# A change to a kernel

A Trainium2 kernel in raw Bass. Each change is traced through the code before it is run; then its result is given, and at the end why.

## The inputs

The reference program's inputs, by name, type and shape:

~~~text
L0_attn_hidden_states: float32 [2, 1024, 256]
L0_attn_Wqkv_w: float32 [4096, 256]
L0_attn_Wqkv_b: float32 [4096]
L0_attn_lambda_q1: float32 [128]
L0_attn_lambda_k1: float32 [128]
L0_attn_lambda_q2: float32 [128]
L0_attn_lambda_k2: float32 [128]
L0_attn_subln_w: float32 [256]
L0_attn_out_w: float32 [256, 2048]
L0_attn_out_b: float32 [256]
L0_ffn_W1: float32 [1024, 256]
L0_ffn_W2: float32 [256, 1024]
L0_ffn_W3: float32 [1024, 256]
L1_attn_Wq: float32 [256, 256]
L1_attn_bq: float32 [256]
L1_attn_Wk: float32 [256, 256]
L1_attn_bk: float32 [256]
L1_attn_Wv: float32 [256, 256]
L1_attn_bv: float32 [256]
L1_attn_Wo: float32 [256, 256]
L1_attn_bo: float32 [256]
L1_ffn_w12: float32 [8, 256, 256]
L1_ffn_w3: float32 [8, 256, 128]
L1_ffn_router_w: float32 [8, 256]
L1_ffn_expert_bias: float32 [8]
L1_ffn_sw1: float32 [1024, 256]
L1_ffn_sw2: float32 [1024, 256]
L1_ffn_sw3: float32 [256, 1024]
~~~

## The kernel

This version passes the check below. Parts that the changes do not touch are left out, as marked.

~~~python
from contextlib import ExitStack
import numpy as np
import concourse.bass as bass
from concourse import mybir
F32 = mybir.dt.float32
F32R = mybir.dt.float32r
BF16 = mybir.dt.bfloat16
ACT = mybir.ActivationFunctionType
ALU = mybir.AluOpType
AX = mybir.AxisListType
P = 128
B, T, HID = 2, 1024, 256
NT = T // P
KC = HID // P
HALF = 512
EPS = 1e-5
D0 = 128
GROUPS0 = 4
HEADS0 = 8
E0 = 2 * D0
LAMBDA_INIT = float(0.8 - 0.6 * np.exp(-0.3 * 1))
SCALE0 = float(D0 ** -0.5)
PROJ0 = 2 * D0 + 2 * 2 * D0 + E0
UNITS0 = 12
SPLIT_STEPS = (4, 5, 7, 12)
V_STEPS = 4
STEPS0 = 2 * NT
HEADS1, D1 = 16, 16
GROUPS1 = 4
SLOT1 = 64
PIECES1 = 12
MAX_ROW = 32
SCALE1 = float(D1 ** -0.5)
CH_F0, CH_SHARED, CH_ROUTED = 8, 8, 8
EXPERTS = 8
CHUNKS = CH_F0 + CH_SHARED + CH_ROUTED
QUAD = 4
FFN_COLS = 2 * KC * P + HID
def build(nc, d):
    with ExitStack() as ctx:
        program(nc, d, ctx)
def program(nc, d, ctx):
    def sem(name):
        return ctx.enter_context(nc.semaphore(name))
    def sb(name, shape, dt=F32, scope=ctx):
        return scope.enter_context(nc.sbuf_tensor(name, shape, dt))
    ps = [ctx.enter_context(nc.psum_tensor(f"ps{i}", [P, 2 * HALF], F32)) for i in range(4)]
    ring = [ps[0][:, 0:HALF], ps[0][:, HALF:], ps[1][:, 0:HALF], ps[1][:, HALF:]]
    xt_bank = [ps[2][:, 0:HALF], ps[2][:, HALF:], ps[3][:, 0:HALF], ps[3][:, HALF:]]
    X = sb("X", [P, NT, HID])
    XT_h = sb("XT_h", [P, KC, T], F32R)
    XT_l = sb("XT_l", [P, KC, T], F32R)
# ... lines 53 to 56 left out
    subln = sb("subln", [P, KC])
# ... lines 58 to 67 left out
    bva = sb("bva", [P, E0])
# ... lines 69 to 84 left out
    with ExitStack() as s:
        O = sb("O", [P, NT, 4, E0], F32, s)
# ... lines 87 to 93 left out
        V_h = sb("V_h", [P, NT, E0], F32R, s)
        V_l = sb("V_l", [P, NT, E0], F32R, s)
# ... lines 96 to 104 left out
        Wo_raw = sb("Wo_raw", [P, 4, HID], F32, s)
        Wo_h = sb("Wo_h", [P, 4, HID], F32R, s)
        Wo_l = sb("Wo_l", [P, 4, HID], F32R, s)
# ... lines 108 to 121 left out
    QS = sb("QS", [P, 4, T], F32R, s)
    nmax1_cols = sb("nmax1_cols", [P, NT, P], F32R, s)
    with ExitStack() as s:
# ... lines 125 to 132 left out
        LG = Hf[0]
# ... lines 134 to 142 left out
    with ExitStack() as s:
# ... lines 144 to 150 left out
        KS = sb("KS", [P, 2, T], F32R, s)
        PT = sb("PT", [P, PIECES1, HALF], F32, s)
# ... lines 153 to 164 left out
    wo_in = sem("wo_in")
# ... lines 166 to 191 left out
    pj_mm = sem("pj_mm")
    pj_hi = sem("pj_hi")
    pj_dve = sem("pj_dve")
    v_hi = sem("v_hi")
    v_lo = sem("v_lo")
# ... lines 197 to 209 left out
    wo_scaled = sem("wo_scaled")
    wo_hi = sem("wo_hi")
    wo_lo = sem("wo_lo")
# ... lines 213 to 219 left out
    y_mm = sem("y_mm")
# ... lines 221 to 276 left out
    y1_mm = sem("y1_mm")
    def pass3(pe, out, a_h, a_l, b_h, b_l, start, stop, **kw):
        nc.tensor.matmul(out, a_h, b_h, start=start, stop=False, **kw)
        nc.tensor.matmul(out, a_h, b_l, start=False, stop=False, **kw)
        return nc.tensor.matmul(out, a_l, b_h, start=False, stop=stop, **kw)
    def tile(i, n=P):
        return slice(i * n, (i + 1) * n)
    def key_span(i):
        w = (i + 1) * P
        return [(a, min(max(w, a + 2 * P), a + HALF)) for a in range(0, w, HALF)]
    def tail0(last):
        u = [("u", i) for i in range(0 if last else UNITS0)]
        return [("t", STEPS0 - 2), *u[0:2], ("v", STEPS0 - 3), *u[2:4], ("t", STEPS0 - 1), ("v", STEPS0 - 2),
                *u[4:8], ("v", STEPS0 - 1), *u[8:]]
    def out0(s, late):
        t = 2 * (s - NT) + 1
        if s == NT - 1:
            return [("t", 0)] if late else []
        if not NT <= s < NT + NT // 2:
            return []
        return [("t", i) for i in (t + late,) if i < NT] + [("y", t - 1 + late)]
    def slot1(j, last):
        order = """t0 a0 uk0 t1 a1 uq0 t2 a2 zk0 t3 a3 zq0 n1 o0 uk1 t4 a4 t5 a5 uq1 v0 zk1 c0 t6 a6 zq1 n0 t7 a7
                   t8 a8 t9 a9 v1 t10 t11 a10 a11 v2 c1""".split()
        tokens = [(x.rstrip("0123456789"), int(x.lstrip("abcdefghijklmnopqrstuvwxyz"))) for x in order]
        dropped = set()
        if last and j == 3:
            dropped |= {("a", k) for k in range(PIECES1)} | {("n", 0)}
        if j % 2 == 1 or (last and j == 2):
            dropped |= {(k, h) for k in ("uk", "uq", "zk", "zq") for h in range(2)}
        if j == 0:
            dropped |= {("o", 0)}
        return [t for t in tokens if t not in dropped] + ([("end", 0)] if j == 3 else [])
# ... lines 310 to 312 left out
    def quads(eng, n, body):
        if n > 2:
            with eng.Fori(0, n - 1) as q:
                body(q, False)
        else:
            body(0, False)
        body(n - 1, True)
    def a_piece(k):
        i, a = (k, 0) if k < 4 else (4 + (k - 4) // 2, (k - 4) % 2 * HALF)
        z = min((i + 1) * P, a + HALF)
        return i, a, z, max(z, a + 2 * P)
    def t_piece(k):
        kb = k % 4 + (4 if k >= 8 else 0)
        half = 0 if k < 4 else HALF
        return kb, max(half, kb * P), half + HALF
    LN_B = 4 * NT
    UNITS_IT = UNITS0 + NT
    R_B = 20
    CONSTS = 9
    block = ctx.enter_context(nc.Block())
    @block.sync
    def _(sp):
        def load_wa(g):
            sp.dma_start(Wa_raw[:], d["wa"][g]).then_inc(wa_in, 16)
        def load_ba(g):
            sp.dma_start(ba[:], d["ba"][g]).then_inc(ba_in, 16)
            sp.dma_start(bva[:], d["bva"][g].partition_broadcast(P)).then_inc(ba_in, 16)
        def load_wb(g):
            sp.dma_start(Wb_raw[:], d["wb"][g]).then_inc(wb_in, 16)
        def load_bb(g):
            sp.dma_start(bb[:], d["bb"][g]).then_inc(bb_in, 16)
            sp.dma_start(alibi[:], d["alibi"][g]).then_inc(bb_in, 16)
        def load_chunk(b, c, j, down):
            cc = b * CHUNKS + c
            sp.wait_ge(fw_lo, cc + 1)
            sp.dma_start(Fw_raw[j % 2][:, 0:2 * KC * P], d["fa"][c]).then_inc(fw_in[j % 2], 16)
            sp.dma_start(Fw_raw[j % 2][:, 2 * KC * P:], down).then_inc(fw_in[j % 2], 16)
        def load_x(b):
            sp.dma_start(Xn[:], d["x"][b].rearrange("(t p) n -> p t n", p=P)).then_inc(x_in, 16)
# ... lines 352 to 409 left out
    def _(pe):
# ... lines 411 to 423 left out
        def wait_xt(b, k):
            pe.wait_ge(xt_lo, LN_B // 2 * b + 4 * k + 4)
        def project0(it, u):
            if u == 0:
                pe.wait_ge(wa_lo, 4 * it + 4)
            if u < UNITS0:
                if u >= 4:
                    pe.wait_ge(pj_dve, UNITS_IT * it + u - 3)
                w, n = tile(u // 2), tile(u % 2, HALF)
                for c in range(KC):
                    mm = pass3(pe, ring[u % 4], Wa_h[:, c, w], Wa_l[:, c, w], XT_h[:, c, n], XT_l[:, c, n],
                               c == 0, c == KC - 1)
            else:
                t, w = u - UNITS0, slice(UNITS0 // 2 * P, PROJ0)
                if t >= 2:
                    pe.wait_ge(pj_dve, UNITS_IT * it + u - 1)
                for c in range(KC):
                    mm = pass3(pe, ring[u % 2 * 2 + 1][:, 0:E0], XT_h[:, c, tile(t)], XT_l[:, c, tile(t)],
                               Wa_h[:, c, w], Wa_l[:, c, w], c == 0, c == KC - 1)
            mm.then_inc(pj_mm, 1)
        def out_transpose(it, t):
            pe.wait_ge(on_done, NT * it + t + 1)
            if t >= 1:
                pe.wait_ge(ot_lo, NT * it + t)
            for c in range(4):
                mm = nc.tensor.transpose(ps[3][:, HALF + c * P:HALF + (c + 1) * P], On[t % 2][:, c // 2, tile(c % 2)],
                                         ident[:])
            mm.then_inc(ot_ps, 1)
        def out_product(it, t):
            if t == 0:
                pe.wait_ge(wo_lo, it + 2)
            pe.wait_ge(ot_lo, NT * it + t + 1)
            for c in range(4):
                mm = pass3(pe, ring[t % 2 * 2 + 1][:, 0:HID], OT_h[t % 2][:, c, :], OT_l[t % 2][:, c, :], Wo_h[:, c, :],
                           Wo_l[:, c, :], c == 0, c == 3)
            mm.then_inc(y_mm, 1)
        def attn0_group(b, g, out, last):
            it = b * GROUPS0 + g
            def project_out(s, late):
                for kind, t in out0(s, late) if out else ():
                    if kind == "t":
                        out_transpose(it - 1, t)
                    else:
                        if t >= 2:
                            pe.wait_ge(y_added, 3 * NT * b + NT * (g - 1) + t - 1)
                        out_product(it - 1, t)
            def scores(n):
                h, i = n // NT, n % NT
                if out and n == NT + NT // 2:
                    pe.wait_ge(y_added, 3 * NT * b + NT * g)
                if n == 0:
                    pe.wait_ge(pj_dve, UNITS_IT * it + UNITS0)
                if n == V_STEPS:
                    pe.wait_ge(pj_dve, UNITS_IT * it + UNITS_IT)
                for m in range(2):
                    if n >= 1:
                        pe.wait_ge(exp_done[m], STEPS0 * it + n)
                    for a, z in key_span(i):
                        mm = pass3(pe, ps[m][:, a:z], Q_h[:, h, m, tile(i)], Q_l[:, h, m, tile(i)],
                                   K_h[:, m, a:z], K_l[:, m, a:z], True, True)
                    mm = nc.tensor.matmul(ps[m][:, tile(i)], ident_bf[:], mask_bf[:],
                                          start=False, stop=True, skip_group_check=True)
                    mm.then_inc(s_ready[m], 1)
            def weigh_values(n):
                i = n % NT
                if n < NT:
                    pe.wait_ge(v_lo, NT * it + n + 1)
                pe.wait_ge(pt_lo, STEPS0 * it + n + 1)
                if n >= 1:
                    pe.wait_ge(o_done, STEPS0 * it + n)
                for kb in range(i + 1):
                    mm = pass3(pe, ps[3][:, 0:E0], PT_h[n % 2][:, tile(kb)], PT_l[n % 2][:, tile(kb)], V_h[:, kb, :], V_l[:, kb, :],
                               kb == 0, kb == i)
                mm.then_inc(pv_done, 1)
            def transpose_p(n):
                pe.wait_ge(p_ready, STEPS0 * it + n + 1)
                if n >= 1:
                    pe.wait_ge(pt_lo, STEPS0 * it + n)
                for kb in range(n % NT + 1):
                    mm = nc.tensor.transpose(ps[2][:, tile(kb)], E1[n % 2][:, tile(kb)], ident[:])
                mm.then_inc(pt_ps, 1)
            for s in range(STEPS0):
                if s >= 2:
                    transpose_p(s - 2)
                scores(s)
                if s < V_STEPS:
                    project0(it, UNITS0 + 2 * s)
                    project0(it, UNITS0 + 2 * s + 1)
                project_out(s, 0)
                if s >= 3:
                    weigh_values(s - 3)
                project_out(s, 1)
            for kind, n in tail0(last):
                if kind == "u":
                    if n % 2 == 0 and n < 4:
                        pe.wait_ge(exp_done[n // 2], STEPS0 * it + STEPS0)
                    project0(it + 1, n)
                elif kind == "t":
                    transpose_p(n)
                else:
                    weigh_values(n)
        def attn0_out(b):
            it = b * GROUPS0 + GROUPS0 - 1
            out_transpose(it, 0)
            for t in range(NT):
                if t + 1 < NT:
                    out_transpose(it, t + 1)
                if t >= 2:
                    pe.wait_ge(z_done, LN_B * b + t - 1)
                out_product(it, t)
        def gate_up(b, c, j):
            cc = b * CHUNKS + c
            pe.wait_ge(fw_lo, cc + 3)
            for h in range(2):
                pe.wait_ge(gu_used, 2 * cc + h + 1)
                for k, ready in ((0, gate_mm), (1, up_mm)):
                    for kc in range(KC):
                        w, n = tile(k * KC + kc), tile(h, HALF)
                        mm = pass3(pe, ps[2 + h][:, tile(k, HALF)], Fw_h[j][:, w], Fw_l[j][:, w],
                                   XT_h[:, kc, n], XT_l[:, kc, n], kc == 0, kc == KC - 1)
                    mm.then_inc(ready, 1)
        def down(b, c, j):
            cc = b * CHUNKS + c
            w = slice(2 * KC * P, FFN_COLS)
            for t in range(NT):
                if t % 4 == 0:
                    pe.wait_ge(h_lo, 2 * cc + t // 4 + 5)
                mm = pass3(pe, ring[t // 2][:, tile(t % 2, HID)], H_h[j % 2][:, tile(t)], H_l[j % 2][:, tile(t)],
                           Fw_h[j][:, w], Fw_l[j][:, w], False, True, skip_group_check=True)
                if t in (1, 3, 5):
                    mm.then_inc(y_bank, 1)
            mm.then_inc(down_mm, 1)
        def ffn(b, layer, c0, chunks):
            def body(q, last):
                for j in range(QUAD):
                    c = q * QUAD + (c0 + j)
                    if not (last and j == QUAD - 1):
                        gate_up(b, c + 1, (j + 1) % QUAD)
                    if j == 0:
                        pe.wait_ge(y_zero, 2 * b + layer + 1)
                    down(b, c, j)
# ... lines 565 to 571 left out
        def values1(b, t):
            if t == 0:
                pe.wait_ge(wv_lo, b + 1)
                wait_xt(b, 2)
            if t >= 2:
                pe.wait_ge(v1_done, NT * b + t - 1)
            for c in range(KC):
                mm = pass3(pe, ring[2 + t % 2][:, 0:HID], XT_h[:, c, tile(t)], XT_l[:, c, tile(t)], Wv_h[:, 0, c, :],
                           Wv_l[:, 0, c, :], c == 0, c == KC - 1)
            mm.then_inc(v1_mm, 1)
# ... lines 582 to 595 left out
        def score_piece(H, j, k):
            if k == 0 and j % 2 == 0:
                pe.wait_ge(ks_done, H + 3)
                pe.wait_ge(qs_done, H + 3)
            pe.wait_ge(a_used, PIECES1 * H + k + 1)
            i, a, z, scored = a_piece(k)
            bank = ps[0][:, tile(k % 2, HALF)]
            mm = nc.tensor.matmul(bank[:, 0:scored - a], QS[:, j, tile(i)], KS[:, j // 2, a:scored], start=True, stop=True)
            if z == (i + 1) * P:
                mm = nc.tensor.matmul(bank[:, z - P - a:z - a], ident_bf[:], mask_bf[:], start=False, stop=True,
                                      skip_group_check=True)
            mm.then_inc(a_ready, 1)
        def max_rows(H, h):
            pe.wait_ge(nm_lo, 2 * H + h + 1)
            for i in range(4):
                mm = nc.tensor.transpose(ps[3][:, tile(i)], nmax1_cols[:, 4 * h + i, :].bitcast(F32), ident[:])
            mm.then_inc(nt_ps, 1)
        def attn1_group(b, g, last):
            it = b * GROUPS1 + g
            def score_piece_t(H, j, k):
                if k in (0, 4):
                    pe.wait_ge(n_done, 2 * H + (2 if k else 1))
                pe.wait_ge(t_used, PIECES1 * H + k + 1)
                kb, a, z = t_piece(k)
                bank, base = ps[1][:, tile(k % 2, HALF)], z - HALF
                n = min(a, z - 2 * P)
                mm = nc.tensor.matmul(bank[:, n - base:], KS[:, j // 2, tile(kb)], QS[:, j, n:z], start=True, stop=True)
                if a == kb * P:
                    mm = nc.tensor.matmul(bank[:, a - base:a - base + P], mask_bf[:], ident_bf[:], start=False, stop=True,
                                          skip_group_check=True)
                mm.then_inc(t_ready, 1)
            def weigh_values(H, j, rd):
                pe.wait_ge(t_used, PIECES1 * H + 4 * rd + 4 + 2)
                if rd == 0:
                    pe.wait_ge(vs_done, H + 1)
                if rd < 2:
                    pe.wait_ge(ots_done[rd], H + 1)
                for c in range(4):
                    kb, a, z = t_piece(4 * rd + c)
                    mm = nc.tensor.matmul(ps[2][32 * c:32 * c + 32, a:z], Vs[:, kb, j, :],
                                          PT[:, 4 * rd + c, a - (z - HALF):], start=rd < 2, stop=True,
                                          skip_group_check=rd == 2, tile_position=(0, 32 * c))
                mm.then_inc(pv1_done, 1)
            def output(H, pieces):
                pe.wait_ge(uk_full, pieces)
                for h in range(2):
                    pe.wait_ge(ots_done[h], H + 2)
                for t in range(NT):
                    mm = nc.tensor.matmul(ps[3][:, HALF + t * 32:HALF + t * 32 + 32], OTs[:, tile(t)], isum[:],
                                          start=True, stop=True)
                mm.then_inc(o_ps, 1)
            for j in range(4):
                H = it * 4 + j
# ... lines 649 to 739 left out
    def _(act):
        def x_parts(b, k):
            for j in range(NT // 2):
                act.wait_ge(xt_ps, LN_B // 2 * b + 4 * k + j + 1)
                nc.scalar.activation(XT_h[:, :, tile(j, 2 * P)], xt_bank[j].rearrange("p (c n) -> p c n", c=KC),
                                     ACT.Copy).then_inc(xt_hi, 1)
        def ln_sqrt(b, k):
            for h in range(2):
                act.wait_ge(ln_ag, LN_B * b + NT * k + 4 * h + 4)
                nc.scalar.activation(sd[:, tile(h, 4)], mv[:, tile(h, 4), 1], ACT.Sqrt, bias=eps_col[:]).then_inc(ln_sd, 1)
        def split_wa(it, i):
            if i == 0:
                act.wait_ge(wa_in, 16 * it + 16)
                q = slice(2 * D0, UNITS0 // 2 * D0)
                nc.scalar.mul(Wa_raw[:, :, q], Wa_raw[:, :, q], SCALE0).then_inc(wa_scaled, 1)
                act.wait_ge(wa_scaled, it + 1)
            part = (slice(None), i // 2, tile(i % 2, PROJ0 // 2))
            nc.scalar.copy(Wa_h[part], Wa_raw[part]).then_inc(wa_hi, 1)
        def scale_ba(it):
            act.wait_ge(ba_in, 32 * it + 32)
            nc.scalar.mul(ba[:, 2:6], ba[:, 2:6], SCALE0).then_inc(ba_scaled, 1)
            act.wait_ge(ba_scaled, it + 1)
        def take0(it, u):
            if u < UNITS0:
                act.wait_ge(pj_mm, UNITS_IT * it + u + 1)
                dst = K_h[:, u // 2, tile(u % 2, HALF)] if u < 4 else \
                    Q_h[:, (u - 4) // 4, (u - 4) // 2 % 2, tile(u % 2, HALF)]
                nc.scalar.activation(dst, ring[u % 4], ACT.Identity, bias=ba[:, u // 2:u // 2 + 1]).then_inc(pj_hi, 1)
        def out_root(it):
            act.wait_ge(or_var, it + 1)
            nc.scalar.activation(orms[:, 1], orms[:, 0], ACT.Sqrt).then_inc(or_act, 1)
        def out_high(it, t):
            if t >= 2:
                act.wait_ge(y_mm, NT * it + t - 1)
            act.wait_ge(ot_ps, NT * it + t + 1)
            nc.scalar.copy(OT_h[t % 2][:], ps[3][:, HALF:].rearrange("p (c n) -> p c n", c=4)).then_inc(ot_hi, 1)
        def attn0_group(b, g, out, last):
            it = b * GROUPS0 + g
            def project_out(s, late):
                for kind, t in out0(s, late) if out else ():
                    if kind == "t":
                        out_high(it - 1, t)
            def high(n):
                w = (n % NT + 1) * P
                act.wait_ge(pt_ps, STEPS0 * it + n + 1)
                if n >= 2:
                    act.wait_ge(pv_done, STEPS0 * it + n - 1)
                nc.scalar.copy(PT_h[n % 2][:, 0:w], ps[2][:, 0:w]).then_inc(pt_hi, 1)
            def squares(n):
                act.wait_ge(o_done, STEPS0 * it + n + 1)
                act.wait_ge(sq_done, STEPS0 * it + n + 1)
                nc.scalar.activation(sq_junk[:].unsqueeze(1), O[:, n % NT, bass.ds(g % 2 * 2 + n // NT, 1), :], ACT.Square,
                                     accum_out=ssq[:, bass.ds(g % 2 * STEPS0 + n, 1)]).then_inc(sq_done, 1)
            for s in range(STEPS0):
                if s >= 2:
                    high(s - 2)
                w = (s % NT + 1) * P
                for m, e in ((0, E1[s % 2]), (1, E2[s % 2])):
                    if m == 1:
                        project_out(s, 0)
                    act.wait_ge(nmax_ready[m], STEPS0 * it + s + 1)
                    nc.scalar.activation(e[:, 0:w], ps[m][:, 0:w], ACT.Exp, bias=nmax[:, s % 4, m:m + 1],
                                         accum_out=lsum[:, s % 4, m:m + 1]).then_inc(exp_done[m], 1)
                if s < V_STEPS:
                    for t in (2 * s, 2 * s + 1):
                        act.wait_ge(pj_dve, UNITS_IT * it + UNITS0 + t + 1)
                        nc.scalar.copy(V_h[:, t, :], O[:, t, bass.ds(g % 2 * 2 + 1, 1), :]).then_inc(v_hi, 1)
                if s >= 4:
                    squares(s - 4)
                if out and s == NT - 2:
                    out_root(it - 1)
                project_out(s, 1)
                if s in SPLIT_STEPS:
                    split_wa(it + 1, SPLIT_STEPS.index(s))
                if s == STEPS0 - 1:
                    scale_ba(it + 1)
                if s == NT + NT // 2 + 1:
                    if out:
                        act.wait_ge(y_mm, NT * it)
                    act.wait_ge(wo_scaled, KC * it + KC)
                    nc.scalar.copy(Wo_h[:], Wo_raw[:]).then_inc(wo_hi, 1)
            for kind, n in tail0(last):
                if kind == "u":
                    take0(it + 1, n)
                elif kind == "t":
                    high(n)
                else:
                    squares(n - 1)
            squares(STEPS0 - 1)
        def attn0_out(b):
            it = b * GROUPS0 + GROUPS0 - 1
            out_root(it)
            for t in range(NT):
                out_high(it, t)
        def ffn_split(b, c, j):
            cc = b * CHUNKS + c
            act.wait_ge(fw_in[j % 2], b * (CHUNKS * 16) + (c + (2 - j % 2)) * 16)
            nc.scalar.copy(Fw_h[j][:], Fw_raw[j % 2][:]).then_inc(fw_hi, 1)
        def ffn(b, c0, chunks, routed_from):
            def body(q, last, routed=False):
                for j in range(QUAD):
# ... lines 841 to 845 left out
                    for h in range(2):
# ... lines 847 to 851 left out
                        else:
                            act.wait_ge(gu_used, 2 * cc + h + 3)
                        nc.scalar.copy(H_h[j % 2][:, tile(h, HALF)], Hf[j % 2][:, tile(h, HALF)]).then_inc(h_hi, 1)
            ffn_split(b, c0, 0)
            if routed_from is None:
# ... lines 857 to 862 left out
        def split_wb(it):
            act.wait_ge(wb_in, 16 * it + 16)
            nc.scalar.copy(Wb_h[:], Wb_raw[:]).then_inc(wb_hi, 1)
        def stack1(kind, p, h, it):
            done = 4 * it + 2 * p + h
            if kind == "uq":
                act.wait_ge(bb_in, 32 * it + 32)
                act.wait_ge(u_mm, 2 * done + 2)
                act.wait_ge(qs_done, done + 1)
                nc.scalar.activation(st_q[:], ps[3][:, 0:HALF], ACT.Identity, bias=bb[:, p:p + 1]).then_inc(uq_full, 1)
                act.wait_ge(uq_full, done + 1)
                nc.scalar.mul(neg_q[:], st_q[:], bsel[:, 0:1]).then_inc(uq_neg, 1)
            elif kind == "zk":
                act.wait_ge(uk_full, done + 1)
                nc.scalar.mul(neg_k[:], st_k[:], bsel[:, 1:2]).then_inc(uk_neg, 1)
        def max_rows(H, j, h):
            rows = slice(j % 2 * SLOT1 + MAX_ROW, j % 2 * SLOT1 + MAX_ROW + 2)
            act.wait_ge(nt_ps, 2 * H + h + 1)
            nc.scalar.copy(QS[rows, j, tile(h, HALF)], ps[3][rows, 0:HALF]).then_inc(n_done, 1)
        def attn1_group(b, g, last):
            it = b * GROUPS1 + g
            for j in range(4):
                H = it * 4 + j
# ... lines 886 to 903 left out
        def attn1_out(b):
            for j in range(NT // 2):
                act.wait_ge(o1t_ps, 4 * b + j + 1)
                nc.scalar.copy(O1T_h[:, :, tile(j, 2 * P)],
                               xt_bank[j].rearrange("p (c n) -> p c n", c=KC)).then_inc(o1t_hi, 1)
        def router(b):
            act.wait_ge(rw_in, 16 * b + 16)
            nc.scalar.copy(Rw_h[:], Rw_raw[:]).then_inc(rw_hi, 1)
            act.wait_ge(lg_t, b + 1)
            nc.scalar.activation(ta[:], ps[1][:].rearrange("p (t n) -> p t n", t=NT)[:, :, 0:EXPERTS], ACT.Exp,
                                 scale=-1.0).then_inc(sig_exp, 1)
# ... lines 915 to 955 left out
    def _(dve):
        def x_parts(b, k):
            for j in range(NT // 2):
                dve.wait_ge(xt_hi, LN_B // 2 * b + 4 * k + j + 1)
                n = tile(j, 2 * P)
                nc.vector.tensor_tensor(XT_l[:, :, n], xt_bank[j].rearrange("p (c n) -> p c n", c=KC),
                                        XT_h[:, :, n].bitcast(F32), ALU.subtract).then_inc(xt_lo, 1)
        def residual(b, k, t, y):
            nc.vector.tensor_tensor(X[:, t, :], y, X[:, t, :], ALU.add).then_inc(z_done, 1)
        def stats(b, k, t):
            dve.wait_ge(z_done, LN_B * b + NT * k + t + 1)
            nc.vector.bn_stats(st[:, t, :], X[:, t, :]).then_inc(ln_st, 1)
        def moments(b, k, h):
            dve.wait_ge(ln_st, LN_B * b + NT * k + 4 * h + 4)
            dve.nop(nofuse=True)
            for t in range(4 * h, 4 * h + 4):
                nc.vector.bn_aggr(mv[:, t, :], st[:, t, :]).then_inc(ln_ag, 1)
        def layernorm(b, k, h):
            n = 8 * b + 2 * k + h + 1
            dve.wait_ge(ln_sd, n)
            nc.vector.reciprocal(rstd[:, tile(h, 4)], sd[:, tile(h, 4)]).then_inc(ln_rs, 1)
            dve.wait_ge(ln_rs, n)
            for t in range(4 * h, 4 * h + 4):
                nc.vector.tensor_scalar(X[:, t, :], X[:, t, :], mv[:, t, 0:1], rstd[:, t:t + 1], ALU.subtract,
                                        ALU.mult).then_inc(ln_done, 1)
# ... lines 981 to 993 left out
        def take0(it, u):
            h, l = (K_h, K_l) if u < 4 else (Q_h, Q_l)
            at = (slice(None), u // 2) if u < 4 else (slice(None), (u - 4) // 4, (u - 4) // 2 % 2)
            at += (tile(u % 2, HALF),)
            dve.wait_ge(pj_hi, UNITS0 * it + u + 1)
            nc.vector.scalar_tensor_tensor(out=l[at], in0=ring[u % 4], scalar=ba[:, u // 2:u // 2 + 1],
                                           in1=h[at].bitcast(F32), op0=ALU.add,
                                           op1=ALU.subtract).then_inc(pj_dve, 1)
        def out_mean(it, g):
            dve.wait_ge(sq_done, STEPS0 * it + STEPS0 + 1)
            nc.vector.tensor_scalar(orms[:, 0], ssq[:, bass.ds(g % 2 * STEPS0, STEPS0)], 1.0 / E0, EPS, ALU.mult,
                                    ALU.add).then_inc(or_var, 1)
        def out_rstd(it):
            dve.wait_ge(or_act, it + 1)
            nc.vector.reciprocal(orstd[:], orms[:, 1]).then_inc(or_done, 1)
            dve.wait_ge(or_done, it + 1)
        def out_normalise(it, g, t):
            if t >= 2:
                dve.wait_ge(ot_ps, NT * it + t - 1)
            for h in range(2):
                ins = nc.vector.tensor_scalar(On[t % 2][:, h:h + 1, :], O[:, t, bass.ds(g % 2 * 2 + h, 1), :],
                                              orstd[:, h * NT + t:h * NT + t + 1], None, ALU.mult)
            ins.then_inc(on_done, 1)
        def out_low(it, t):
            dve.wait_ge(ot_hi, NT * it + t + 1)
            nc.vector.tensor_tensor(OT_l[t % 2][:], ps[3][:, HALF:].rearrange("p (c n) -> p c n", c=4),
                                    OT_h[t % 2][:].bitcast(F32), ALU.subtract).then_inc(ot_lo, 1)
        def attn0_group(b, g, out, last):
            it = b * GROUPS0 + g
            def project_out(s, late):
                for kind, t in out0(s, late) if out else ():
                    if kind == "t":
                        out_low(it - 1, t)
                        if 1 <= t < NT - 1:
                            out_normalise(it - 1, g + 1, t + 1)
                    else:
                        dve.wait_ge(y_mm, NT * (it - 1) + t + 1)
                        nc.vector.tensor_tensor(X[:, t, :], ring[t % 2 * 2 + 1][:, 0:HID], X[:, t, :],
                                                ALU.add).then_inc(y_added, 1)
            def mix(n):
                dve.wait_ge(exp_done[1], STEPS0 * it + n + 1)
                nc.vector.reciprocal(rsum[:, n % 8, :], lsum[:, n % 4, :]).then_inc(rsum_ready, 1)
                dve.wait_ge(rsum_ready, STEPS0 * it + n + 1)
                nc.vector.scalar_tensor_tensor(out=mixc[:, n % 4:n % 4 + 1], in0=rsum[:, n % 8, 1:2],
                                               scalar=lsum[:, n % 4, 0:1], in1=neglam[:], op0=ALU.mult,
                                               op1=ALU.mult).then_inc(mix_ready, 1)
            def low(n):
                w = (n % NT + 1) * P
                dve.wait_ge(pt_hi, STEPS0 * it + n + 1)
                nc.vector.tensor_tensor(PT_l[n % 2][:, 0:w], ps[2][:, 0:w], PT_h[n % 2][:, 0:w].bitcast(F32),
                                        ALU.subtract).then_inc(pt_lo, 1)
            def output(n):
                dve.wait_ge(pv_done, STEPS0 * it + n + 1)
                nc.vector.tensor_scalar(O[:, n % NT, bass.ds(g % 2 * 2 + n // NT, 1), :],
                                        ps[3][:, 0:E0].unsqueeze(1), rsum[:, n % 8, 0:1], None,
                                        ALU.mult).then_inc(o_done, 1)
            for s in range(STEPS0):
                if s >= 1:
                    mix(s - 1)
                if out and s == NT - 1:
                    dve.wait_ge(xb_done, 2 * b + 1)
                    out_rstd(it - 1)
                    for t in range(2):
                        out_normalise(it - 1, g + 1, t)
                if s >= 2:
                    low(s - 2)
                for m in range(2):
                    dve.wait_ge(s_ready[m], STEPS0 * it + s + 1)
                    nc.vector.tensor_reduce(nmax[:, s % 4, m:m + 1], ps[m][:, 0:(s % NT + 1) * P], AX.X, ALU.max,
                                            negate=True).then_inc(nmax_ready[m], 1)
                if s < V_STEPS:
                    for t in (2 * s, 2 * s + 1):
                        dve.wait_ge(pj_mm, UNITS_IT * it + UNITS0 + t + 1)
                        nc.vector.tensor_tensor(O[:, t, bass.ds(g % 2 * 2 + 1, 1), :],
                                                ring[t % 2 * 2 + 1][:, 0:E0].unsqueeze(1), bva[:].unsqueeze(1),
                                                ALU.add).then_inc(pj_dve, 1)
                project_out(s, 0)
                if s >= 3:
                    output(s - 3)
                if out and s == NT // 2:
                    out_mean(it - 1, g + 1)
                project_out(s, 1)
            mix(STEPS0 - 1)
            for kind, n in tail0(last):
                if kind == "u":
                    take0(it + 1, n)
                elif kind == "t":
                    low(n)
                else:
                    output(n)
        def attn0_out(b):
            it, g = b * GROUPS0 + GROUPS0 - 1, GROUPS0 - 1
            out_mean(it, g)
            out_rstd(it)
            for t in range(2):
                out_normalise(it, g, t)
            out_low(it, 0)
            def next_tile(t):
                if t + 1 < NT:
                    out_low(it, t + 1)
                if t + 2 < NT:
                    out_normalise(it, g, t + 2)
                dve.wait_ge(y_mm, NT * it + t + 1)
            add_norm(b, 0, next_tile, lambda t: ring[t % 2 * 2 + 1][:, 0:HID])
        def ffn(b, layer, c0, chunks, routed):
# ... lines 1099 to 1104 left out
            with dve.Fori(0, chunks // QUAD) as q:
                for j in range(QUAD):
                    c = q * QUAD + (c0 + j)
                    cc = b * CHUNKS + c
                    for h in range(2):
# ... lines 1110 to 1113 left out
                        nc.vector.tensor_tensor(Hf[j % 2][:, n], ps[2 + h][:, HALF:], silu_g[h][:],
                                                ALU.mult).then_inc(gu_used, 1)
                        if routed:
                            dve.wait_ge(gu_used, 2 * cc + h + 3)
                            dve.wait_ge(comb_in, EXPERTS * 16 * b + EXPERTS * 16)
                            nc.vector.tensor_tensor(Hf[j % 2][:, n], Hf[j % 2][:, n],
                                                    comb_bc[:, bass.ds(q * QUAD + j, 1), tile(h, 4)]
                                                    .rearrange("p e t n -> p (e t n)"), ALU.mult).then_inc(hm_done, 1)
        def ffn_out(b, k, c_end):
            def bank(t):
                if t < 6:
                    dve.wait_ge(y_bank, 3 * CHUNKS * b + 3 * c_end - 2 + t // 2)
                else:
                    dve.wait_ge(down_mm, b * CHUNKS + c_end + 2)
            add_norm(b, k, bank, lambda t: ring[t // 2][:, tile(t % 2, HID)])
        def stack1(kind, p, h, it):
            done, n = 4 * it + 2 * p + h, tile(h, HALF)
            if kind == "uk":
# ... lines 1132 to 1134 left out
                nc.vector.scalar_tensor_tensor(out=st_k[:], in0=ps[3][:, HALF:], scalar=bb[:, 2 + p:3 + p],
                                               in1=alibi[:, p, n], op0=ALU.add, op1=ALU.add).then_inc(uk_full, 1)
            elif kind == "zq":
                dve.wait_ge(uq_neg, done + 1)
# ... lines 1139 to 1161 left out
        def attn1_group(b, g, last):
            it = b * GROUPS1 + g
            def output(H, j):
                o = ps[3][:, HALF:HALF + NT * 32].rearrange("p (t e) -> p t e", t=NT)
                dve.wait_ge(o_ps, H + 1)
                nc.vector.reciprocal(rsum1[:], o[:, :, D1]).then_inc(rs1_done, 1)
                dve.wait_ge(rs1_done, H + 1)
                nc.vector.tensor_tensor(O1[:, :, bass.ds(g * 4 * D1 + j * D1, D1)], o[:, :, 0:D1],
                                        rsum1[:].unsqueeze(2).to_broadcast([P, NT, D1]), ALU.mult).then_inc(o1_done, 1)
            for j in range(4):
                H = it * 4 + j
# ... lines 1173 to 1184 left out
        def attn1_out(b):
            for j in range(NT // 2):
                dve.wait_ge(o1t_hi, 4 * b + j + 1)
                n = tile(j, 2 * P)
                nc.vector.tensor_tensor(O1T_l[:, :, n], xt_bank[j].rearrange("p (c n) -> p c n", c=KC),
                                        O1T_h[:, :, n].bitcast(F32), ALU.subtract).then_inc(o1t_lo, 1)
            dve.wait_ge(xb_done, 2 * b + 2)
            add_norm(b, 2, lambda t: dve.wait_ge(y1_mm, NT * b + t // 2 * 2 + 2),
                     lambda t: ring[t // 2][:, tile(t % 2, HID)])
# ... lines 1194 to 1199 left out
            def then(ins):
                done[0] += 1
                ins.then_inc(rt_dve, 1)
                dve.wait_ge(rt_dve, R_B * b + done[0])
            def over_e(a):
                return a[:].unsqueeze(2).to_broadcast([P, NT, EXPERTS])
            def over_t(a):
                return a[:].unsqueeze(1).to_broadcast([P, NT, EXPERTS])
            def pick_first_best(vals, tmp, dst):
                then(nc.vector.tensor_reduce(tm[:], vals, AX.X, ALU.max))
                then(nc.vector.tensor_tensor(tmp, vals, over_e(tm), ALU.is_equal))
                then(nc.vector.tensor_tensor(tmp, tmp, over_t(first), ALU.mult))
                then(nc.vector.tensor_reduce(tm[:], tmp, AX.X, ALU.max))
                then(nc.vector.tensor_tensor(dst, tmp, over_e(tm), ALU.is_equal))
# ... lines 1214 to 1231 left out
        for n, h in enumerate((1, 2, 4)):
            v, o = (a[:].rearrange("p (g r h) n -> p g r (h n)", r=2, h=h) for a in (src, dst))
            nc.vector.tensor_tensor(o[:, :, 0], v[:, :, 0], v[:, :, 1], ALU.add).then_inc(pre_dve, 1)
            nc.vector.tensor_tensor(o[:, :, 1], v[:, :, 0], v[:, :, 1], ALU.subtract).then_inc(pre_dve, 1)
            dve.wait_ge(pre_dve, 2 + 2 * n)
# ... lines 1237 to 1251 left out
        nc.vector.scalar_tensor_tensor(out=neglam[:], in0=lam_exp[:, 1:2], scalar=-LAMBDA_INIT, in1=lam_exp[:, 0:1],
                                       op0=ALU.add, op1=ALU.subtract).then_inc(pre_dve, 1)
        dve.wait_ge(pre_dve, 14)
        with dve.Fori(0, B) as b:
# ... lines 1256 to 1269 left out
            for kind, n in FIRST1:
                if kind in ("uk", "zq"):
                    stack1(kind, 0, n, b * GROUPS1)
                elif kind == "V":
                    dve.wait_ge(v1_mm, NT * b + n + 1)
                    nc.vector.tensor_tensor(V1[:, n, :], ring[2 + n % 2][:, 0:HID], rows_bc[:, 2, :],
                                            ALU.add).then_inc(v1_done, 1)
                    if n == 0:
                        nc.vector.memset(ps[2][:, 0:HALF], 0.0).then_inc(o_zero, 1)
# ... lines 1279 to 1290 left out
    def _(pool):
        def low(dst, full, high):
            return nc.gpsimd.tensor_tensor(dst, full, high.bitcast(F32), ALU.subtract)
        def split_wa(it, i):
            pool.wait_ge(wa_hi, 4 * it + i + 1)
            part = (slice(None), i // 2, tile(i % 2, PROJ0 // 2))
            low(Wa_l[part], Wa_raw[part], Wa_h[part]).then_inc(wa_lo, 1)
        def attn0_group(b, g):
            it = b * GROUPS0 + g
            for n in range(STEPS0):
                if n < V_STEPS:
                    for t in (2 * n, 2 * n + 1):
                        pool.wait_ge(v_hi, NT * it + t + 1)
                        low(V_l[:, t, :].unsqueeze(1), O[:, t, bass.ds(g % 2 * 2 + 1, 1), :],
                            V_h[:, t, :].unsqueeze(1)).then_inc(v_lo, 1)
                w = (n % NT + 1) * P
                e1, e2 = E1[n % 2][:, 0:w], E2[n % 2][:, 0:w]
                pool.wait_ge(mix_ready, STEPS0 * it + n + 1)
                pool.nop(nofuse=True)
                nc.gpsimd.tensor_scalar(e2, e2, mixc[:, n % 4:n % 4 + 1], 1.0, ALU.mult,
                                        ALU.mult).then_inc(mix_scaled, 1)
                pool.wait_ge(mix_scaled, STEPS0 * it + n + 1)
                nc.gpsimd.tensor_tensor(e1, e1, e2, ALU.add).then_inc(p_ready, 1)
                if n in SPLIT_STEPS:
                    split_wa(it + 1, SPLIT_STEPS.index(n))
                if n == NT + NT // 2:
                    pool.wait_ge(wo_in, 16 * it + 16)
                    pool.nop(nofuse=True)
                    for c in range(KC):
                        w = Wo_raw[:].rearrange("p (h c) n -> p c h n", c=KC)[:, c]
                        nc.gpsimd.tensor_scalar(w, w, subln[:, c:c + 1], 1.0, ALU.mult, ALU.mult).then_inc(wo_scaled, 1)
                if n == NT + NT // 2 + 1:
                    pool.wait_ge(wo_hi, it + 1)
                    low(Wo_l[:], Wo_raw[:], Wo_h[:]).then_inc(wo_lo, 1)
        def add_bias(src, row):
            nc.gpsimd.tensor_tensor(X[:], src[:], rows_bc[:, row, :].unsqueeze(1).to_broadcast([P, NT, HID]),
                                    ALU.add).then_inc(xb_done, 1)
        def ffn(b, c0, chunks):
            def split(c, j):
                pool.wait_ge(fw_hi, b * CHUNKS + c + 1)
                low(Fw_l[j][:], Fw_raw[j % 2][:], Fw_h[j][:]).then_inc(fw_lo, 1)
            def body(q, last):
                for j in range(QUAD):
                    c = q * QUAD + (c0 + j)
                    if not (last and j == QUAD - 1):
                        split(c + 1, (j + 1) % QUAD)
                    for h in range(2):
                        n = tile(h, HALF)
                        pool.wait_ge(h_hi, 2 * (b * CHUNKS + c) + h + 1)
                        low(H_l[j % 2][:, n], Hf[j % 2][:, n], H_h[j % 2][:, n]).then_inc(h_lo, 1)
                    if c0 == 0 and c < len(fills):
                        nc.gpsimd.memset(*fills[c]).then_inc(qs_zero, 1)
            fills = [(QS[:, j].bitcast(F32), 0.0) for j in range(4)] + [(nmax1_cols[:].bitcast(F32), 0.0), (Vs[:], 1.0)]
            split(c0, 0)
            quads(pool, chunks // QUAD, body)
        def split_wb(it):
            pool.wait_ge(wb_hi, it + 1)
            low(Wb_l[:], Wb_raw[:], Wb_h[:]).then_inc(wb_lo, 1)
        def stack1(p, h, it):
            pool.wait_ge(uk_neg, 4 * it + 2 * p + h + 1)
            nc.gpsimd.tensor_tensor(KS[:, p, tile(h, HALF)], st_k[:], neg_k[:].bitcast(F32), ALU.add).then_inc(ks_done, 1)
        def head_values(j, col):
            pool.nop(nofuse=True)
            nc.gpsimd.tensor_copy(Vs[:, :, j, 0:D1], V1[:, :, bass.ds(col, D1)]).then_inc(vs_done, 1)
        def attn1_group(b, g):
            it = b * GROUPS1 + g
            for j in range(4):
                if j == 1:
                    split_wb(it + 1)
                for kind, n in slot1(j, False):
                    if kind == "zk":
                        stack1(1 if j == 0 else 0, n, it + (0 if j == 0 else 1))
                pool.wait_ge(pv1_done, 3 * (it * 4 + j) + 3 + 3)
                head_values(j, (g + 1) * 4 * D1 + j * D1)
# ... lines 1365 to 1378 left out
        with pool.Fori(0, B) as b:
# ... lines 1380 to 1386 left out
            pool.wait_ge(wv_hi, b + 1)
            low(Wv_l[:], Wv_raw[:], Wv_h[:]).then_inc(wv_lo, 1)
            split_wb(b * GROUPS1)
            for h in range(2):
# ... lines 1391 to 1405 left out
def kernel(**inputs):
# ... lines 1407 to 1410 left out
    def rows(w):
        return w.T.reshape(-1, P, w.shape[0]).transpose(1, 0, 2)
    w, bias = a["L0_attn_Wqkv_w"], a["L0_attn_Wqkv_b"]
    nq, nk = 2 * HEADS0 * D0, 2 * GROUPS0 * D0
    wa, ba, bva = [], [], []
# ... lines 1416 to 1450 left out
    def chunks(gate, up):
        return [np.concatenate([rows(g).reshape(P, -1), rows(u).reshape(P, -1)], axis=1)
                for g, u in zip(gate.reshape(-1, P, HID), up.reshape(-1, P, HID))]
# ... lines 1454 to 1462 left out
    arrays = {
# ... lines 1464 to 1472 left out
        "isum": np.tile(np.eye(32, dtype=f32), (4, 1)),
# ... lines 1474 to 1481 left out
    d = {k[3:]: nc.dram_tensor(k, v.shape, F32, kind="ExternalInput").ap() for k, v in arrays.items()}
    d["out"] = nc.dram_tensor("out", (B, T, HID), F32, kind="ExternalOutput").ap()
    d["w2s"] = nc.dram_tensor("w2s", (CH_F0, P, HID), F32, kind="Internal").ap()
    d["combs"] = nc.dram_tensor("combs", (NT * EXPERTS, P), F32, kind="Internal").ap()
# ... lines 1486 to 1489 left out
~~~

## The check

Each version is built for the chip and then run in the instruction-level simulator with its race detector on. The run must end, and the outputs must be finite and agree with the reference within bounds. A version can fail by a data race, a semaphore race, a deadlock, NaN or inf, wrong values, a read of memory that it has not written, or a refusal by the build. The simulator fills memory that was never written with NaN and refuses most reads of bytes that still belong to an earlier tile.

## Change 1, to the kernel above

~~~diff
--- before.py
+++ after.py
@@ -22,8 +22,7 @@
 SCALE0 = float(D0 ** -0.5)
 PROJ0 = 2 * D0 + 2 * 2 * D0 + E0
 UNITS0 = 12
-SPLIT_STEPS = (4, 5, 7, 12)
-V_STEPS = 4
+SPLIT_STEPS = (8, 9, 10, 11)
 STEPS0 = 2 * NT
 HEADS1, D1 = 16, 16
 GROUPS1 = 4
@@ -284,10 +283,14 @@
     def key_span(i):
         w = (i + 1) * P
         return [(a, min(max(w, a + 2 * P), a + HALF)) for a in range(0, w, HALF)]
+    def v_tiles(s):
+        return (2 * s, 2 * s + 1) if s < 2 else (s + 2,) if s + 2 < NT else ()
+    def v_bank(t):
+        return slice(HALF + t % 2 * E0, HALF + (t % 2 + 1) * E0)
     def tail0(last):
         u = [("u", i) for i in range(0 if last else UNITS0)]
         return [("t", STEPS0 - 2), *u[0:2], ("v", STEPS0 - 3), *u[2:4], ("t", STEPS0 - 1), ("v", STEPS0 - 2),
-                *u[4:8], ("v", STEPS0 - 1), *u[8:]]
+                *u[4:], ("v", STEPS0 - 1)]
     def out0(s, late):
         t = 2 * (s - NT) + 1
         if s == NT - 1:
@@ -438,11 +441,13 @@
                 if t >= 2:
                     pe.wait_ge(pj_dve, UNITS_IT * it + u - 1)
                 for c in range(KC):
-                    mm = pass3(pe, ring[u % 2 * 2 + 1][:, 0:E0], XT_h[:, c, tile(t)], XT_l[:, c, tile(t)],
+                    mm = pass3(pe, ps[3][:, v_bank(t)], XT_h[:, c, tile(t)], XT_l[:, c, tile(t)],
                                Wa_h[:, c, w], Wa_l[:, c, w], c == 0, c == KC - 1)
             mm.then_inc(pj_mm, 1)
-        def out_transpose(it, t):
+        def out_transpose(it, t, v_it=None):
             pe.wait_ge(on_done, NT * it + t + 1)
+            if t == 0 and v_it is not None:
+                pe.wait_ge(pj_dve, UNITS_IT * v_it + UNITS_IT)
             if t >= 1:
                 pe.wait_ge(ot_lo, NT * it + t)
             for c in range(4):
@@ -462,7 +467,7 @@
             def project_out(s, late):
                 for kind, t in out0(s, late) if out else ():
                     if kind == "t":
-                        out_transpose(it - 1, t)
+                        out_transpose(it - 1, t, it)
                     else:
                         if t >= 2:
                             pe.wait_ge(y_added, 3 * NT * b + NT * (g - 1) + t - 1)
@@ -473,8 +478,6 @@
                     pe.wait_ge(y_added, 3 * NT * b + NT * g)
                 if n == 0:
                     pe.wait_ge(pj_dve, UNITS_IT * it + UNITS0)
-                if n == V_STEPS:
-                    pe.wait_ge(pj_dve, UNITS_IT * it + UNITS_IT)
                 for m in range(2):
                     if n >= 1:
                         pe.wait_ge(exp_done[m], STEPS0 * it + n)
@@ -505,13 +508,15 @@
             for s in range(STEPS0):
                 if s >= 2:
                     transpose_p(s - 2)
-                scores(s)
-                if s < V_STEPS:
-                    project0(it, UNITS0 + 2 * s)
-                    project0(it, UNITS0 + 2 * s + 1)
+                if s != NT:
+                    scores(s)
+                for t in v_tiles(s):
+                    project0(it, UNITS0 + t)
                 project_out(s, 0)
                 if s >= 3:
                     weigh_values(s - 3)
+                if s == NT:
+                    scores(s)
                 project_out(s, 1)
             for kind, n in tail0(last):
                 if kind == "u":
@@ -794,16 +799,17 @@
                 if s >= 2:
                     high(s - 2)
                 w = (s % NT + 1) * P
+                if s == NT:
+                    project_out(s, 0)
                 for m, e in ((0, E1[s % 2]), (1, E2[s % 2])):
-                    if m == 1:
+                    if m == 1 and s != NT:
                         project_out(s, 0)
                     act.wait_ge(nmax_ready[m], STEPS0 * it + s + 1)
                     nc.scalar.activation(e[:, 0:w], ps[m][:, 0:w], ACT.Exp, bias=nmax[:, s % 4, m:m + 1],
                                          accum_out=lsum[:, s % 4, m:m + 1]).then_inc(exp_done[m], 1)
-                if s < V_STEPS:
-                    for t in (2 * s, 2 * s + 1):
-                        act.wait_ge(pj_dve, UNITS_IT * it + UNITS0 + t + 1)
-                        nc.scalar.copy(V_h[:, t, :], O[:, t, bass.ds(g % 2 * 2 + 1, 1), :]).then_inc(v_hi, 1)
+                for t in v_tiles(s):
+                    act.wait_ge(pj_dve, UNITS_IT * it + UNITS0 + t + 1)
+                    nc.scalar.copy(V_h[:, t, :], O[:, t, bass.ds(g % 2 * 2 + 1, 1), :]).then_inc(v_hi, 1)
                 if s >= 4:
                     squares(s - 4)
                 if out and s == NT - 2:
@@ -813,17 +819,17 @@
                     split_wa(it + 1, SPLIT_STEPS.index(s))
                 if s == STEPS0 - 1:
                     scale_ba(it + 1)
-                if s == NT + NT // 2 + 1:
-                    if out:
-                        act.wait_ge(y_mm, NT * it)
-                    act.wait_ge(wo_scaled, KC * it + KC)
-                    nc.scalar.copy(Wo_h[:], Wo_raw[:]).then_inc(wo_hi, 1)
             for kind, n in tail0(last):
                 if kind == "u":
                     take0(it + 1, n)
                 elif kind == "t":
                     high(n)
                 else:
+                    if n == STEPS0 - 2:
+                        if out:
+                            act.wait_ge(y_mm, NT * it)
+                        act.wait_ge(wo_scaled, KC * it + KC)
+                        nc.scalar.copy(Wo_h[:], Wo_raw[:]).then_inc(wo_hi, 1)
                     squares(n - 1)
             squares(STEPS0 - 1)
         def attn0_out(b):
@@ -1057,19 +1063,21 @@
                         out_normalise(it - 1, g + 1, t)
                 if s >= 2:
                     low(s - 2)
+                if s == NT:
+                    project_out(s, 0)
+                    output(s - 3)
                 for m in range(2):
                     dve.wait_ge(s_ready[m], STEPS0 * it + s + 1)
                     nc.vector.tensor_reduce(nmax[:, s % 4, m:m + 1], ps[m][:, 0:(s % NT + 1) * P], AX.X, ALU.max,
                                             negate=True).then_inc(nmax_ready[m], 1)
-                if s < V_STEPS:
-                    for t in (2 * s, 2 * s + 1):
-                        dve.wait_ge(pj_mm, UNITS_IT * it + UNITS0 + t + 1)
-                        nc.vector.tensor_tensor(O[:, t, bass.ds(g % 2 * 2 + 1, 1), :],
-                                                ring[t % 2 * 2 + 1][:, 0:E0].unsqueeze(1), bva[:].unsqueeze(1),
-                                                ALU.add).then_inc(pj_dve, 1)
-                project_out(s, 0)
-                if s >= 3:
-                    output(s - 3)
+                for t in v_tiles(s):
+                    dve.wait_ge(pj_mm, UNITS_IT * it + UNITS0 + t + 1)
+                    nc.vector.tensor_tensor(O[:, t, bass.ds(g % 2 * 2 + 1, 1), :], ps[3][:, v_bank(t)].unsqueeze(1),
+                                            bva[:].unsqueeze(1), ALU.add).then_inc(pj_dve, 1)
+                if s != NT:
+                    project_out(s, 0)
+                    if s >= 3:
+                        output(s - 3)
                 if out and s == NT // 2:
                     out_mean(it - 1, g + 1)
                 project_out(s, 1)
@@ -1298,11 +1306,10 @@
         def attn0_group(b, g):
             it = b * GROUPS0 + g
             for n in range(STEPS0):
-                if n < V_STEPS:
-                    for t in (2 * n, 2 * n + 1):
-                        pool.wait_ge(v_hi, NT * it + t + 1)
-                        low(V_l[:, t, :].unsqueeze(1), O[:, t, bass.ds(g % 2 * 2 + 1, 1), :],
-                            V_h[:, t, :].unsqueeze(1)).then_inc(v_lo, 1)
+                for t in v_tiles(n):
+                    pool.wait_ge(v_hi, NT * it + t + 1)
+                    low(V_l[:, t, :].unsqueeze(1), O[:, t, bass.ds(g % 2 * 2 + 1, 1), :],
+                        V_h[:, t, :].unsqueeze(1)).then_inc(v_lo, 1)
                 w = (n % NT + 1) * P
                 e1, e2 = E1[n % 2][:, 0:w], E2[n % 2][:, 0:w]
                 pool.wait_ge(mix_ready, STEPS0 * it + n + 1)
@@ -1313,15 +1320,13 @@
                 nc.gpsimd.tensor_tensor(e1, e1, e2, ALU.add).then_inc(p_ready, 1)
                 if n in SPLIT_STEPS:
                     split_wa(it + 1, SPLIT_STEPS.index(n))
-                if n == NT + NT // 2:
-                    pool.wait_ge(wo_in, 16 * it + 16)
-                    pool.nop(nofuse=True)
-                    for c in range(KC):
-                        w = Wo_raw[:].rearrange("p (h c) n -> p c h n", c=KC)[:, c]
-                        nc.gpsimd.tensor_scalar(w, w, subln[:, c:c + 1], 1.0, ALU.mult, ALU.mult).then_inc(wo_scaled, 1)
-                if n == NT + NT // 2 + 1:
-                    pool.wait_ge(wo_hi, it + 1)
-                    low(Wo_l[:], Wo_raw[:], Wo_h[:]).then_inc(wo_lo, 1)
+            pool.wait_ge(wo_in, 16 * it + 16)
+            pool.nop(nofuse=True)
+            for c in range(KC):
+                w = Wo_raw[:].rearrange("p (h c) n -> p c h n", c=KC)[:, c]
+                nc.gpsimd.tensor_scalar(w, w, subln[:, c:c + 1], 1.0, ALU.mult, ALU.mult).then_inc(wo_scaled, 1)
+            pool.wait_ge(wo_hi, it + 1)
+            low(Wo_l[:], Wo_raw[:], Wo_h[:]).then_inc(wo_lo, 1)
         def add_bias(src, row):
             nc.gpsimd.tensor_tensor(X[:], src[:], rows_bc[:, row, :].unsqueeze(1).to_broadcast([P, NT, HID]),
                                     ALU.add).then_inc(xb_done, 1)
~~~

### Trace

1. The diff, in order.
 - `SPLIT_STEPS` becomes (8, 9, 10, 11) and `V_STEPS` goes.
 - `v_tiles` and `v_bank` are new. Two 256-column slots share `ps[3][:, HALF:]`.
 - `tail0` moves units 8..11 ahead of `("v", 15)`.
 - PE: `project0` writes V into `v_bank(t)`; `out_transpose` gains a `pj_dve` wait; the n == 4 wait in `scores` goes; at s == 8 `scores` follows `project_out(8, 0)` and `weigh_values(5)`.
 - ACT: V copies follow `v_tiles`; `out_high` precedes the Exps at s == 8; the `Wo_h` copy moves to the tail.
 - DVE: V adds read `v_bank(t)`; order changes at s == 8.
 - Pool: `V_l` follows `v_tiles`; the `Wo` work moves after the loop.

2. Does `v_tiles` cover each tile once? s=0 gives (0,1), s=1 (2,3), s=2 (4), s=3 (5), s=4 (6), s=5 (7), and s=6 gives 8, which is not below NT. There are eight tiles in ascending order, so `pj_mm`, `pj_dve`, `v_hi` and `v_lo` keep their totals. `weigh_values(n)` runs at s=n+3 and wants `v_lo` n+1. Tile 3 is made at s=1 and tile 7 at s=5, before step 10. The counts agree.

3. Does the later V projection lose its weights? PE reads the V columns of `Wa_h` until s=5. ACT waits on `pj_dve` for tile 7 at s=5 before `split_wa` at s=8. Pool's low split waits `wa_hi` at steps 8..11. Four increments per group remain, so `wa_lo` 4*it+4 can be met. Closed for the printed queues; the sync queue's order is left out.

4. At s == 8, `out_product(it-1, 0)` now writes `ring[1]`, the upper bank of `ps[0]`, before `scores(8)` waits for `exp_done`. Does the Exp of step 7, which reads 1024 columns there, come first? The product waits `ot_lo` for tile 0. `out_low(0)` waits `ot_hi`, and `out_high(0)` stands at ACT step 7 in `project_out(7, 1)`, after both Exps. The Trainium skill calls ScalarE strict FIFO. The chain Exp, `out_high`, `out_low`, product closes the missing direct wait. DVE's step-7 reductions precede that `out_low` as well.

5. Is there a cycle at s == 8? PE does `transpose_p(6)`, transpose 1, product 0, `weigh_values(5)`, then scores. ACT does `high(6)`, `out_high(1)`, then the Exps. DVE does `low(6)`, `out_low(1)`, normalise 2, the y add, `output(5)`, then the reductions. Transpose 1 needs `on_done` 2 and `ot_lo` 1, both from step 7. `weigh_values(5)` needs `o_done` 5, which `output(4)` gave at step 7. `p_ready` 7 needs `mix(6)` from DVE step 7. The orders match, so nothing circles.

6. The tail: ACT reaches `("v", 14)` and waits `wo_scaled` KC*it+KC. Pool scales after n=15, which needs `mix(15)`, issued by DVE before its tail. Pool then waits `wo_hi` it+1, given by that ACT copy. Neither Pool wait depends on later ACT work. `y_mm` NT*it still guards the old `Wo_h`. Units 4..11 wait on `pj_dve` and use `ring[u % 4]`, while `weigh_values(15)` uses `ps[3][:, 0:E0]`, another bank. With `last`, `u` is empty and the v entries remain. The unseen `wo_in` producer cannot be judged.

7. Does V share its bank with the output transposes? These use `ps[3][:, HALF:]` too. `out_transpose` for t=0 waits `UNITS_IT * v_it + UNITS_IT`, so every V add of this group is complete. In the other direction, `out_product(it-1, 7)` waited for the last `ot_lo` before PE issued the next group's V. The first V matmul is closed on both sides. `v_it=None` in `attn0_out` follows normalisation that DVE issues long after its V adds.

8. Are the two V slots ordered by bank? `v_bank(0)` is columns 512:768 and `v_bank(1)` is 768:1024. At 4 bytes these are bytes 2048..3071 and 3072..4095 of `ps[3]`: one 2 KiB bank, all four quadrants. Formerly tile t used `ring[t % 2 * 2 + 1]`, whose two members lie in separate banks.

9. First trip: PE issues `project0(it, 12)`, then `project0(it, 13)`. The second has t=1, so `if t >= 2` adds no wait. DVE waits `pj_mm` UNITS_IT*it+13, met when tile 0 finishes, and reads columns 512:768. Six matmuls of tile 1 may then be writing 768:1024. Does the reduction ahead of the add delay it enough? It waits only on `s_ready`, signalled before both V tiles, so it gives no completion of tile 1.

10. Middle trip: t=3 has u=15 and waits `pj_dve` UNITS_IT*it+14, which means tiles 0 and 1 are read. DVE starts tile 2's add at `pj_mm` UNITS_IT*it+15. Tile 2's read and tile 3's write again have no edge.

11. Last trip: t=7 at s=5 waits only for tile 5's add directly. `scores(5)` waits `exp_done` for step 4, but DVE's tile-6 add follows the step-4 reductions and ACT's Exps do not wait for it. Does another PE wait cover it? `transpose_p(3)` needs `mix(3)` and `low(2)`, which DVE issues before tile 6's add, and `weigh_values(2)` comes after the projection. The pair tile-6 read and tile-7 write can therefore also be open.

12. Is this harmful although columns differ? Tile 1's `start=True` clears only accumulation bits, and tile 0's group is complete, so data would survive that. The Trainium skill, on PSUM, says a TensorE write against a VectorE read on one bank and quadrant collides at disjoint columns too, and asks for guarding by bank. The kernel elsewhere waits on whole banks: `y_bank` rises after both tiles of a bank, and `add_norm` gets the `y1_mm` wait `t // 2 * 2 + 2`. Nothing similar stands here.

13. Weighing: order at s == 8, the tail and the counts close. The open place is the V bank, met in the very first group at step 0 with tile 0's add and tile 1's matmuls. It should be reported as a PSUM bank conflict, unless only actual overlap in time counts and the timing happens to separate them. No deadlock or wrong count competes with it.

Verdict before the run: it fails with a data race (chance of passing: 25 in 100).

### Result

The version failed with a data race.

~~~text
PsumBankConflict: PSUM bank conflict (core 0): DVE READ(ps3) and the earlier PE WRITE(ps3) both use PSUM bank 7, partitions 0-31, and nothing orders them: the earlier instruction is PE instruction #116 and engine DVE is only synchronized with PE instructions through #110.
Prior Instruction I-594 :  PE Matmult out=[dt.float32@ps3_set+768:[[1024, 128], [1, 256]]] in=[dt.float32r@Wa_h_set+1792:[[2048, 128], [1, 256]], dt.float32r@XT_l_set+1152:[[2048, 128], [1, 128]]] start_tensor_calc=False stop_tensor_calc=True tile_size=(128, 128) tile_position=(0, 0)  update:S[pj_mm]++1
Current Instruction I-9030 : DVE TensorTensor wait:S[pj_mm]>=R[DVE_tmp_9027] out=[dt.float32@O_set+256:[[8192, 128], [1, 256]]] in=[dt.float32@ps3_set+512:[[1024, 128], [1, 256]], dt.float32@bva_set:[[256, 128], [1, 256]]] op=AluOpType.add  update:S[pj_dve]++1
~~~

## Trying a fix

Step 9 found this. DVE reads `ps3_set+512` in bank 7; PE #116, the last matmul of tile 1, writes `+768`. DVE is synchronized through #110, tile 0's end, leaving #111 to #116 unordered. Steps 10 and 11 name the same slip, so every tile must wait for its predecessor's add.

~~~diff
--- before.py
+++ after.py
@@ -439,6 +439,6 @@
             else:
                 t, w = u - UNITS0, slice(UNITS0 // 2 * P, PROJ0)
-                if t >= 2:
-                    pe.wait_ge(pj_dve, UNITS_IT * it + u - 1)
+                if t >= 1:
+                    pe.wait_ge(pj_dve, UNITS_IT * it + u)
                 for c in range(KC):
                     mm = pass3(pe, ps[3][:, v_bank(t)], XT_h[:, c, tile(t)], XT_l[:, c, tile(t)],
~~~

Tile t-1's add raises `pj_dve` to UNITS_IT*it+UNITS0+t, which is UNITS_IT*it+u, so one engine at a time holds bank 7. That add waits only for scores and a tile PE has already issued, so no cycle forms. All V tiles share the line. The remaining risk is a hidden fault in the moved `Wo` work, in the new order at s == 8, or in the left-out sync queue. Chance of passing: 82 in 100.

The patched version passed the check.

The pass confirms that ordering each V write after the preceding add cures the fault; the patched version was not run on a chip. Bank 7 no longer has one tile's matmuls beside the previous tile's read, so two slots buy no overlap. "must wait for its predecessor's add" holds for a shared bank; separate banks could serve. "That add waits only" is false: DVE's earlier waits, those in `mix` and `low` among them, precede it too. That no cycle forms rests on the run, which ended without a deadlock.

## Why change 1 failed

The deciding rule, in the message and the Trainium skill's PSUM page, is that a bank × quadrant must be ordered between two engines even at disjoint columns. The kernel before the change was protected by alternating `ring[1]` and `ring[3]`, two banks, with the wait under `if t >= 2` for the last add that read the same bank.

A chip would be harmed whenever the accesses overlap: the PSUM page measured TensorE writes against VectorE reads at disjoint columns as an error with mostly wrong read data. This kernel was not run there.

The trace in hindsight. Steps 8 and 9 decided it and hold. Step 13's doubt whether only overlap in time counts is settled for the checker, which says "nothing orders them". The later pairs of steps 10 and 11 were not shown by the failing run, which stopped at the first; the patched version orders them with the same wait. Its pass brought out no fault in the order at s == 8 or in the tail. Step 6's `wo_in` producer and step 3's sync queue stay on left-out lines, and the check ran them without an error.

To carry over. When a change moves PSUM slots that are used in alternation, compute each slot's 2 KiB bank and its quadrants. If two slots share a bank and a quadrant, require an order between any two engines' accesses to them, not only between reuses of the same slot.
